# A change to a kernel

A Trainium2 kernel in Tile for eight cores. Each change is traced through the code before it is run; then its result is given, and at the end why.

## The inputs

From the reference program:

~~~python
kernel_name = 'mk_adj_preln_d4_adj_128_70de87'
~~~

The reference program's inputs, by name, type and shape, before any split over the cores:

~~~text
x: bfloat16 [64, 256, 128]
adj: bfloat16 [64, 256, 256]
L0_gnn_Wq: bfloat16 [128, 128]
L0_gnn_bq: bfloat16 [128]
L0_gnn_Wk: bfloat16 [128, 128]
L0_gnn_bk: bfloat16 [128]
L0_gnn_Wv: bfloat16 [128, 128]
L0_gnn_bv: bfloat16 [128]
L0_gnn_Wo: bfloat16 [128, 128]
L0_gnn_bo: bfloat16 [128]
L1_gnn_W_pre: bfloat16 [128, 128]
L1_gnn_a_snd: bfloat16 [128]
L1_gnn_a_rec: bfloat16 [128]
L2_gnn_W0: bfloat16 [128, 128]
L2_gnn_a_src0: bfloat16 [4, 32]
L2_gnn_a_dst0: bfloat16 [4, 32]
L2_gnn_W1: bfloat16 [128, 128]
L2_gnn_a_src1: bfloat16 [4, 32]
L2_gnn_a_dst1: bfloat16 [4, 32]
L3_gnn_W1: bfloat16 [256, 128]
L3_gnn_b1: bfloat16 [128]
L3_gnn_g1: bfloat16 [128]
L3_gnn_be1: bfloat16 [128]
L3_gnn_W2: bfloat16 [256, 128]
L3_gnn_b2: bfloat16 [128]
L3_gnn_g2: bfloat16 [128]
L3_gnn_be2: bfloat16 [128]
~~~

## The kernel

This version passes the check below. Parts that the changes do not touch are left out, as marked.

~~~python
import concourse.bass as bass
import concourse.tile as tile
from concourse import mybir
from concourse.masks import make_identity
A = mybir.ActivationFunctionType
O = mybir.AluOpType
AX = mybir.AxisListType
F = mybir.dt.float32
B = mybir.dt.bfloat16
NG = 8
R6, K21 = 6, 21
NT = 51
NE = NT * R6
NV = NE - 256
EP = R6 * K21
MASKV = -1e30
def input_shard_spec():
    s = (("core_a", "core_b", "hbm"), None, None)
    return {"x": s, "adj": s}
class Kern:
    def __init__(self, tc, ins, outs):
        self.tc, self.nc, self.ins, self.outs = tc, tc.nc, ins, outs
    def mm(self, out, lhsT, rhs, start=True, stop=True, **k):
        return self.nc.tensor.matmul(out, lhsT, rhs, start=start, stop=stop, **k)
    def after(self, ins, olds):
        for o in olds:
            self.tc.add_manual_dep(ins.ins, o.ins.name, mybir.DependencyInfo(mybir.DependencyClass.NoSync, mybir.DependencyReason.DATA), reason="act table order")
    def burst(self, pbs, evs):
        nc = self.nc
        last = None
        for pb in pbs:
            i = nc.scalar.activation(pb, pb, A.Gelu)
            if last is None:
                for e in evs:
                    self.tc.add_manual_dep(i.ins, e.ins.name, mybir.DependencyInfo(mybir.DependencyClass.Sync, mybir.DependencyReason.DATA), reason="gelu burst")
            else:
                self.after(i, [last])
            last = i
        self.after(nc.scalar.preload_act_table_set("natural_log_exp_and_others"), [last])
    def sm(self, dt=F):
        return self.pp.tile([128, 2048 // (4 if dt == F else 2)], dt, name="sm", tag="sm")
    def big(self):
        return self.pp2.tile([128, 2, 512], F, name="big", tag="big")
    def setup(self):
        nc, ins, cp = self.nc, self.ins, self.cp
        t = lambda n, shape, dt=B: cp.tile(shape, dt, name=n)
        scr = self.sp.tile([128, 2 * NT, 128], B, name="S")[:].rearrange("p a b -> p (a b)")
        used = [0]
        def tmpb(n):
            used[0] += n
            return scr[:, used[0] - n:used[0]]
        self.adjn = [None] * NG
        def ladj(g):
            self.adjn[g] = self.wp.tile([128, 2, 256], B, name="adjn", bufs=2)
            nc.sync.dma_start(out=self.adjn[g][:], in_=ins["adj"][g].rearrange("(p t) j -> p t j", t=2))
            (nc.sync if g else nc.scalar).dma_start(out=self.xin[:, g], in_=ins["x"][g].rearrange("(p t) d -> p t d", t=2))
        self.ladj = ladj
        ladj(0)
        self.idn = t("idn", [128, 128])
        make_identity(nc, self.idn[:])
        self.ones = t("ones", [128, 512])
        nc.vector.memset(self.ones[:], 1.0)
        self.iu = t("iu", [128, 128])
        nc.gpsimd.affine_select(out=self.iu[:], in_=self.ones[:, 0:128], compare_op=O.is_ge, fill=0.0, base=0, pattern=[[1, 128]], channel_multiplier=-1)
        self.epsc = t("epsc", [128, 1])
        nc.vector.memset(self.epsc[:], 1e-8)
        self.iota = t("iota", [128, NV], F)
        nc.gpsimd.iota(self.iota[:], pattern=[[1, NV]], base=1, channel_multiplier=0, allow_small_or_imprecise_dtypes=True)
        self.mhalf4 = t("mhalf", [128, 4], F)
        nc.vector.memset(self.mhalf4[:], -0.5)
        self.mhalf = self.mhalf4[:, 0:2]
        self.chk = t("chk", [128, NG, 52], F)
        self.chk2 = t("chk2", [128, 2, NG, 2], F)
        self.epsln = t("epsln", [128, 1], F)
        nc.vector.memset(self.epsln[:], 1e-5)
        self.x = [None] * NG
        self.st = [dict() for _ in range(NG)]
        nc.scalar.preload_act_table_set("natural_log_exp_and_others")
        W = {}
        for n in ("Wq", "Wk", "Wv", "Wo"):
            W[n] = tmpb(128)
            nc.sync.dma_start(out=W[n], in_=ins["L0_gnn_" + n][:, :])
        self.bqr = t("bqr", [1, 2, 2, 4, 32])
        nc.vector.memset(self.bqr[:], 0.0)
        for i, n in enumerate(("bq", "bk")):
            for q in range(2):
                nc.scalar.dma_start(out=self.bqr[:, i, q, :, 0:16], in_=ins["L0_gnn_" + n][:].rearrange("(o h q c) -> o q h c", o=1, q=2, c=16)[:, q])
        rows = {}
        def row(key):
            r = t("row" + key, [1, 128])
            nc.sync.dma_start(out=r[:], in_=ins[key][:].rearrange("(o c) -> o c", o=1))
            rows[key] = r
            return r
        def brow(key):
            a = ins[key]
            r = t("bc" + key, [128, 128]) if key[:8] in ("L3_gnn_g", "L3_gnn_b") else tmpb(128)
            src = a[:] if len(a.shape) == 1 else a[:, :].flatten()
            nc.sync.dma_start(out=r[:], in_=src.rearrange("(o c) -> o c", o=1).broadcast_to((128, 128)))
            return r
        self.bv, self.bo = row("L0_gnn_bv"), row("L0_gnn_bo")
        yield
        ps = self.sm(B)
        for i, n in enumerate(("Wq", "Wk", "Wv", "Wo")):
            nc.tensor.transpose(ps[:, i * 128:(i + 1) * 128], W[n], self.idn[:])
        self.wqk = t("wqk", [128, 2, 2, 4, 32])
# ... lines 106 to 118 left out
        self.l1w = t("l1w", [128, 130])
        nc.sync.dma_start(out=self.l1w[:, 0:128], in_=ins["L1_gnn_W_pre"][:, :])
        snd, rec = brow("L1_gnn_a_snd"), brow("L1_gnn_a_rec")
        self.l2w = [t(f"l2w{i}", [128, 136]) for i in range(2)]
        asrc, adst = [], []
        for i in range(2):
            nc.sync.dma_start(out=self.l2w[i][:, 0:128], in_=ins[f"L2_gnn_W{i}"][:, :])
            asrc.append(brow(f"L2_gnn_a_src{i}"))
            adst.append(brow(f"L2_gnn_a_dst{i}"))
        w1 = tmpb(256).rearrange("p (t o) -> p t o", t=2)
        nc.sync.dma_start(out=w1, in_=ins["L3_gnn_W1"][:, :].rearrange("(t p) o -> p t o", p=128))
        self.w2 = t("w2", [128, 2, 128])
        nc.sync.dma_start(out=self.w2[:], in_=ins["L3_gnn_W2"][:, :].rearrange("(t p) o -> p t o", p=128))
        b1 = row("L3_gnn_b1")
        self.b2 = row("L3_gnn_b2")
# ... lines 134 to 136 left out
        wa = t("wa", [128, 2], F)
        for i, v in enumerate((rec, snd)):
            nc.vector.tensor_tensor(out=tmp[:], in0=self.l1w[:, 0:128], in1=v[:], op=O.mult)
            nc.vector.tensor_reduce(out=wa[:, i:i + 1], in_=tmp[:], axis=AX.X, op=O.add)
# ... lines 141 to 145 left out
        for i in range(2):
            w4 = t(f"w4_{i}", [128, 2, 4], F)
            for q, v in enumerate((adst[i], asrc[i])):
                nc.vector.tensor_tensor(out=tmp[:], in0=self.l2w[i][:, 0:128], in1=v[:], op=O.mult)
                nc.vector.tensor_reduce(out=w4[:, q, :], in_=tmp[:].rearrange("p (h c) -> p h c", h=4), axis=AX.X, op=O.add)
# ... lines 151 to 157 left out
        cm = tmpb(12 * K21).rearrange("p (a b c) -> p a b c", a=2, b=6)
        nc.gpsimd.memset(cm, 1.0)
        nc.gpsimd.affine_select(out=cm, in_=cm, compare_op=O.is_equal, fill=0.0, base=0, pattern=[[0, 2], [-1, 6], [-6, K21]], channel_multiplier=1)
        self.cmask = t("cmask", [128, 12], F)
        nc.vector.tensor_reduce(out=self.cmask[:], in_=cm.rearrange("p a b c -> p (a b) c"), axis=AX.X, op=O.add)
# ... lines 163 to 176 left out
        self.be = t("be", [128, 17, 128])
        nc.gpsimd.affine_select(out=self.be[:], in_=self.be1[:, :].unsqueeze(1).broadcast_to((128, 17, 128)), compare_op=O.is_equal, fill=0.0, base=0, pattern=[[-1, 17], [0, 128]], channel_multiplier=1)
        self.rr = t("rr", [128, 17, 128])
        nc.gpsimd.memset(self.rr[:], 0.0)
        nc.gpsimd.affine_select(out=self.rr[:, :, 0:EP], in_=self.ones[:, 0:1].unsqueeze(2).broadcast_to((128, 17, EP)), compare_op=O.is_equal, fill=0.0, base=0, pattern=[[-6, 17], [0, K21], [-1, 6]], channel_multiplier=1)
        self.sdt = []
        for i in range(2):
# ... lines 184 to 187 left out
    def ln(self, x, g, dst, psum=False):
        nc, wp = self.nc, self.wp
        eng = nc.vector
        bst = wp.tile([128, 2, 6], F, name="bst", bufs=6)
        mv = wp.tile([128, 2, 2], F, name="mv", bufs=6)
        rs = wp.tile([128, 2], F, name="rs", bufs=6)
        for i in range(2):
            nc.vector.bn_stats(out=bst[:, i], in_=x[:, i])
            nc.vector.bn_aggr(out=mv[:, i], in_=bst[:, i])
        nc.gpsimd.tensor_scalar(out=rs[:], in0=mv[:, :, 1], scalar1=1e-5, scalar2=None, op0=O.add)
        nc.gpsimd.tensor_tensor(out=rs[:], in0=rs[:], in1=self.mhalf, op=O.pow)
        for i in range(2):
            eng.tensor_scalar(out=dst[:, i], in0=x[:, i], scalar1=mv[:, i, 0:1], scalar2=rs[:, i:i + 1], op0=O.subtract, op1=O.mult)
    def lnT(self, x, g, V=None):
        nc, wp = self.nc, self.wp
        hn = wp.tile([128, 2, 128], B, name="hn", bufs=3)
# ... lines 204 to 206 left out
        for i in range(2):
            nc.tensor.transpose(ps[:, i * 128:(i + 1) * 128], hn[:, i], self.idn[:])
        n = 256 if V is None else 332
        hT = (wp if V is None else self.gp).tile([128, n], B, name="hT" if V is None else "hT3", bufs=4)
        nc.any.tensor_scalar(out=hT[:, 0:256], in0=ps[:, 0:256], scalar1=0.0, scalar2=None, op0=O.max)
        if V is not None:
            pv = self.sm()
            for i in range(2):
                self.mm(pv[:, 0:NV], hn[:, i], V[:, i], start=i == 0, stop=i == 1)
            nc.scalar.activation(hT[:, 256:NE], pv[:, 0:NV], A.Relu)
            nc.gpsimd.memset(hT[:, NE:332], 0.0)
        yield
        return hT
    def prep(self, g):
        nc, gp, wp = self.nc, self.gp, self.wp
        s = self.st[g]
        if g:
            self.ladj(g)
        an = self.adjn[g]
        ax = gp.tile([128, 2, NE], B, name="ax", bufs=4)
        s["ax"] = ax
        ps = self.sm(B)
        for j in range(2):
            for i in range(2):
                nc.tensor.transpose(ps[:, j * 256 + i * 128:j * 256 + i * 128 + 128], an[:, i, j:256:2], self.idn[:])
        nc.vector.tensor_copy(out=ax[:, :, 0:256], in_=ps[:, 0:512].rearrange("p (t n) -> p t n", t=2))
        mt = wp.tile([128, 2, NE], B, name="mt", bufs=1)
        nc.vector.tensor_scalar(out=mt[:, :, 0:256], in0=ax[:, :, 0:256], scalar1=0.0, scalar2=None, op0=O.not_equal)
        b0 = wp.tile([128, 2, 256], B, name="b0")
        s["b0"] = b0
        nc.vector.tensor_scalar(out=b0[:], in0=ax[:, :, 0:256], scalar1=0.0, scalar2=MASKV, op0=O.is_equal, op1=O.mult)
        m12 = gp.tile([128, 2, 256], B, name="m12", bufs=3)
        s["m12"] = m12
        nc.vector.tensor_scalar(out=m12[:], in0=ax[:, :, 0:256], scalar1=0.0, scalar2=None, op0=O.is_gt)
        nc.gpsimd.affine_select(out=m12[:], in_=m12[:], compare_op=O.not_equal, fill=1.0, base=0, pattern=[[-128, 2], [1, 256]], channel_multiplier=-1)
        yield
        dg = self.sm()
        for i in range(2):
            for j in range(2):
                self.mm(dg[:, i:i + 1], mt[:, j, i * 128:(i + 1) * 128], self.ones[:, 0:1], start=j == 0, stop=j == 1)
        ov = wp.tile([128, 2], B, name="ov")
        dc = self.chk2[:, 0, g]
        nc.vector.tensor_copy(out=dc, in_=dg[:, 0:2])
        nc.vector.tensor_scalar(out=ov[:], in0=dc, scalar1=float(K21), scalar2=None, op0=O.is_gt)
        rk = self.sm()
        self.mm(rk[:, 0:1], self.iu[:], ov[:, 0:1])
        self.mm(rk[:, 1:2], self.ones[:, 0:128], ov[:, 0:1], stop=False)
        self.mm(rk[:, 1:2], self.iu[:], ov[:, 1:2], start=False)
        rm = self.chk2[:, 1, g]
        nc.vector.tensor_tensor(out=rm, in0=rk[:, 0:2], in1=ov[:], op=O.mult)
        V = gp.tile([128, 2, NV], B, name="V", bufs=4)
        s["V"] = V
        for i in range(2):
            nc.gpsimd.tensor_scalar(out=V[:, i], in0=self.iota[:], scalar1=rm[:, i:i + 1], scalar2=None, op0=O.is_equal)
        yield
        av = self.sm()
        for j in range(2):
            for i in range(2):
                self.mm(av[:, j * NV:(j + 1) * NV], an[:, i, j:256:2], V[:, i], start=i == 0, stop=i == 1)
        nc.vector.tensor_copy(out=ax[:, :, 256:NE], in_=av[:, 0:2 * NV].rearrange("p (t n) -> p t n", t=2))
        nc.vector.tensor_scalar(out=mt[:, :, 256:NE], in0=ax[:, :, 256:NE], scalar1=0.0, scalar2=None, op0=O.not_equal)
        vp = self.sm(B)
        for i in range(2):
            nc.tensor.transpose(vp[0:NV, i * 128:(i + 1) * 128], V[:, i], self.idn[:])
        vT = gp.tile([NV, 256], B, name="vT", bufs=5)
        s["vT"] = vT
        nc.any.tensor_copy(out=vT[:], in_=vp[0:NV, 0:256])
        yield
        pos = self.big()
        self.mm(pos[:, 0, 0:NE], self.iu[:], mt[:, 0])
        self.mm(pos[:, 1, 0:NE], self.ones[:, 0:128], mt[:, 0], stop=False)
        self.mm(pos[:, 1, 0:NE], self.iu[:], mt[:, 1], start=False)
        pm = gp.tile([128, 2, NE], B, name="pm", bufs=4)
        s["pm"] = pm
        nc.vector.tensor_tensor(out=pm[:], in0=pos[:, :, 0:NE], in1=mt[:], op=O.mult)
        nc.vector.tensor_scalar(out=pm[:, :, 256:NE], in0=pm[:, :, 256:NE], scalar1=float(K21), scalar2=None, op0=O.subtract)
        yield
    def layer0(self, g):
        nc, wp = self.nc, self.wp
# ... lines 286 to 288 left out
        qk = wp.tile([128, 2, 2, 256], B, name="qk", bufs=2)
        for w in range(2):
# ... lines 291 to 295 left out
            if w == 0:
                nc.any.tensor_copy(out=qk[:, w], in_=p[:].rearrange("p (a b) -> p a b", a=2))
            else:
                nc.any.tensor_copy(out=qk[:, w], in_=p[:].rearrange("p (a b) -> p a b", a=2))
        yield
# ... lines 301 to 309 left out
        for q in range(2):
            EW = wp.tile([128, 2, 2, 4, 256], B, name="EW", bufs=3)
            E, Wt = EW[:, 0], EW[:, 1]
            for j in range(2):
# ... lines 314 to 321 left out
                nc.scalar.activation(E[:, j].rearrange("p (a b) n -> p a (b n)", a=2), sc[:], A.Exp)
                nc.vector.tensor_tensor(out=Wt[:, j], in0=E[:, j], in1=s["ax"][:, j, 0:256].unsqueeze(1).broadcast_to((128, 4, 256)), op=O.mult)
            yield
            for i in range(2):
# ... lines 326 to 334 left out
        cx = wp.tile([128, 2, 128], B, name="cx")
# ... lines 336 to 339 left out
        cT = wp.tile([128, 256], B, name="cT")
        nc.any.tensor_copy(out=cT[:], in_=pt[:, 0:256])
        yield
        po = self.sm()
        for i in range(2):
            o = po[:, i * 128:(i + 1) * 128]
            self.mm(o, cT[:, i * 128:(i + 1) * 128], self.wvo[:, 1], stop=False)
            self.mm(o, self.ones[0:1, 0:128], self.bo[:], start=False)
        self.x[g] = self.gp.tile([128, 2, 128], F, name="x", bufs=5)
        nc.vector.tensor_tensor(out=self.x[g][:], in0=po[:, 0:256].rearrange("p (t d) -> p t d", t=2), in1=x0, op=O.add)
        yield
    def layer1(self, g):
        nc, wp = self.nc, self.wp
        s, x = self.st[g], self.x[g]
        hT = yield from self.lnT(x, g)
        pn = self.sm()
        nat = pn[:, 0:260].rearrange("p (t c) -> p t c", t=2)
        for i in range(2):
            self.mm(nat[:, i], hT[:, i * 128:(i + 1) * 128], self.l1w[:])
        pb = self.sm()
        self.mm(pb[:, 0:256], self.was[:], hT[:])
        es = self.chk[:, g, 16:18]
        cr = self.chk[:, g, 18:20]
        nc.scalar.activation(cr, nat[:, :, 128], A.Exp, scale=0.8)
        nc.scalar.activation(es, nat[:, :, 129], A.Exp)
        ab = wp.tile([128, 256], B, name="ab")
        eb = wp.tile([128, 256], B, name="eb")
        nc.scalar.activation(ab[:], pb[:, 0:256], A.Exp, scale=-0.8)
        nc.scalar.activation(eb[:], pb[:, 0:256], A.Exp)
        yield
        G = wp.tile([128, 2, 256], B, name="G1")
        for i in range(2):
            nc.vector.tensor_scalar(out=G[:, i], in0=ab[:], scalar1=cr[:, i:i + 1], scalar2=None, op0=O.max)
        Gm = G
        nc.vector.tensor_tensor(out=Gm[:], in0=G[:], in1=s["m12"][:], op=O.mult)
        zz = wp.tile([128, 256], B, name="zz", bufs=1)
        Z = wp.tile([128, 2], F, name="Z")
        for i in range(2):
            nc.vector.tensor_tensor_reduce(out=zz[:], in0=Gm[:, i], in1=eb[:], scale=1.0, scalar=0.0, op0=O.mult, op1=O.add, accum_out=Z[:, i:i + 1])
        yield
        rz = wp.tile([128, 2], F, name="rz")
        nc.vector.reciprocal(out=rz[:], in_=Z[:])
        hs = wp.tile([128, 2, 128], B, name="hs")
        nc.vector.tensor_tensor(out=hs[:], in0=nat[:, :, 0:128], in1=rz[:].unsqueeze(2).broadcast_to((128, 2, 128)), op=O.mult)
        po = self.sm()
        for i in range(2):
            for j in range(2):
                self.mm(po[:, i * 128:(i + 1) * 128], Gm[:, j, i * 128:(i + 1) * 128], hs[:, j], start=j == 0, stop=j == 1)
        for i in range(2):
            nc.vector.scalar_tensor_tensor(out=x[:, i], in0=po[:, i * 128:(i + 1) * 128], scalar=es[:, i:i + 1], in1=x[:, i], op0=O.mult, op1=O.add)
        yield
    def gat(self, g, l, hT):
        nc, wp = self.nc, self.wp
# ... lines 393 to 395 left out
        for i in range(2):
            self.mm(nat[:, i], hT[:, i * 128:(i + 1) * 128], self.l2w[l][:])
        pb = self.big()
        pbv = pb[:].rearrange("p a (b n) -> p (a b) n", b=2)
        for h in range(4):
            self.mm(pbv[:, h], self.ws[l][:, h], hT[:])
# ... lines 402 to 404 left out
        wh = wp.tile([128, 2, 4, 33], B, name="wh")
# ... lines 406 to 408 left out
        Ab = wp.tile([128, 4, 256], B, name="Ab", bufs=2)
        nc.scalar.activation(Ab[:], pbv, A.Exp, scale=0.8)
        Gm = []
        for j in range(2):
            yield
            G = wp.tile([128, 4, 256], B, name="G2", bufs=3)
            Gm.append(G)
            for h in range(4):
                nc.vector.tensor_scalar(out=G[:, h], in0=Ab[:, h], scalar1=bj[:, j, h:h + 1], scalar2=None, op0=O.max)
            nc.vector.tensor_tensor(out=G[:], in0=G[:], in1=s["m12"][:, j].unsqueeze(1).broadcast_to((128, 4, 256)), op=O.mult)
        yield
        po = self.sm()
# ... lines 421 to 426 left out
        rd = wp.tile([128, 8], F, name="rd2")
        nc.vector.reciprocal(out=rd[:], in_=pov[:, :, :, 32].rearrange("p t h -> p (t h)"))
        o = wp.tile([128, 8, 32], F, name="o2", bufs=1)
        nc.vector.tensor_tensor(out=o[:], in0=pov[:, :, :, 0:32].rearrange("p t h c -> p (t h) c"), in1=rd[:].unsqueeze(2).broadcast_to((128, 8, 32)), op=O.mult)
        yield
        e = wp.tile([128, 256], F, name="e2", bufs=1)
        of = o[:].rearrange("p a c -> p (a c)")
        nc.scalar.activation(e[:], of, A.Exp)
        nc.vector.tensor_scalar(out=e[:], in0=e[:], scalar1=1.0, scalar2=-1.0, op0=O.min, op1=O.add)
        H = wp.tile([128, 2, 128], B if l == 0 else F, name=f"H{l}", bufs=1)
        nc.vector.scalar_tensor_tensor(out=H[:].rearrange("p t d -> p (t d)"), in0=of, scalar=0.0, in1=e[:], op0=O.max, op1=O.add)
        return H
    def layer2(self, g):
        nc, wp = self.nc, self.wp
        x = self.x[g]
        hT = yield from self.lnT(x, g)
        H = yield from self.gat(g, 0, hT)
        ps = self.sm(B)
        for i in range(2):
            nc.tensor.transpose(ps[:, i * 128:(i + 1) * 128], H[:, i], self.idn[:])
        hT2 = wp.tile([128, 256], B, name="hT2")
        nc.any.tensor_copy(out=hT2[:], in_=ps[:, 0:256])
        H = yield from self.gat(g, 1, hT2)
        nc.vector.tensor_tensor(out=x[:], in0=x[:], in1=H[:], op=O.add)
    def l3a(self, g):
        nc, wp, gp = self.nc, self.wp, self.gp
        s, x = self.st[g], self.x[g]
        hT = yield from self.lnT(x, g, s["V"])
        s["hT"] = hT
        p = self.sm()
        for i in range(2):
            self.mm(p[:, i * 128:(i + 1) * 128], hT[:, i * 128:(i + 1) * 128], self.w1g[:, 0])
        cj = gp.tile([128, 2, 128], B, name="cj", bufs=3)
        nc.any.tensor_copy(out=cj[:], in_=p[:, 0:256].rearrange("p (t o) -> p t o", t=2))
        p = self.sm()
        for q in range(3):
            o = p[:, q * 128:(q + 1) * 128]
            self.mm(o, hT[:, 102 * q:102 * q + 128], self.w1g[:, 1], stop=False)
            self.mm(o, self.ones[0:1, 0:128], self.b1g[:], start=False)
        ci = gp.tile([128, 3, 128], B, name="ci", bufs=3)
        nc.any.tensor_copy(out=ci[:], in_=p[:, 0:384].rearrange("p (t o) -> p t o", t=3))
        s["cj"], s["ci"] = cj, ci
        yield
        pj = self.sm()
        self.mm(pj[:, 0:256], self.w1c[:, 0], hT[:, 0:256])
        pi = self.sm()
        self.mm(pi[:, 0:NE], self.w1c[:, 1], hT[:, 0:NE], stop=False)
        self.mm(pi[:, 0:NE], self.b1c[:], self.ones[0:1, 0:NE], start=False)
        cjT = wp.tile([128, 256], B, name="cjT")
        ciT = wp.tile([128, NE], B, name="ciT")
        nc.any.tensor_copy(out=cjT[:], in_=pj[:, 0:256])
        nc.any.tensor_copy(out=ciT[:], in_=pi[:, 0:NE])
        yield
        sj = wp.tile([128, 256], B, name="sj", bufs=1)
        si = wp.tile([128, NE], B, name="si", bufs=1)
# ... lines 482 to 484 left out
        for j in range(2):
            js = slice(j * 128, (j + 1) * 128)
            self.mm(vr[:, j, 0:NE], cjT[:, js], ciT[:], stop=False)
            self.mm(vr[:, j, 0:NE], sj[:, js], self.ones[:, 0:NE], start=False, stop=False)
            self.mm(vr[:, j, 0:NE], self.ones[:, 0:128], si[:], start=False)
        yield
        v = wp.tile([128, 2, NE], F, name="var", bufs=1)
        nc.scalar.activation(v[:], vr[:, :, 0:NE], A.Relu, scale=2.0 / 128)
        nc.scalar.activation(v[:], v[:], A.Ln, bias=self.epsln[:])
        ra = gp.tile([128, 2, NT, 2, 6], B, name="ra", bufs=3)
        s["ra"] = ra
        for j in range(2):
            nc.scalar.activation(ra[:, j, :, 0], v[:, j].rearrange("p (t c) -> p t c", c=6), A.Exp, scale=-0.5)
        nc.gpsimd.tensor_copy(out=ra[:, :, :, 1].rearrange("p j t c -> p (j t) c"), in_=s["ax"][:].rearrange("p j (t c) -> p (j t) c", c=6))
    def build_s(self, g):
        nc = self.nc
        s = self.st[g]
        S = self.sp.tile([128, 2 * NT, 128], B, name="S")
        s["S"] = S
        pm = s["pm"][:].rearrange("p j (t c) -> p (j t) c", c=6)
        nc.vector.tensor_scalar(out=S[:, :, EP:128], in0=pm[:, :, 0:2], scalar1=1000.0, scalar2=None, op0=O.is_equal)
        for k in range(K21):
            if k % 3 == 0:
                yield
            (nc.gpsimd if k % 7 == 5 else nc.vector).tensor_scalar(out=S[:, :, 6 * k:6 * k + 6], in0=pm, scalar1=float(k + 1), scalar2=None, op0=O.is_equal)
    def l3b(self, g):
        nc, wp = self.nc, self.wp
        s, x = self.st[g], self.x[g]
        Sf = s["S"][:].rearrange("p (j t) c -> p j t c", j=2)
        ex = self.big()
        for t in range(NT):
# ... lines 516 to 521 left out
        ea = wp.tile([128, 52, 2, 6], B, name="ea")
        for b, n in ((0, 26), (1, 25)):
            nc.vector.tensor_tensor(out=ea[:, 26 * b:26 * b + n].rearrange("p t a c -> p t (a c)"), in0=ex[:, b, 0:12 * n].rearrange("p (t c) -> p t c", c=12), in1=self.cmask[:].unsqueeze(1).broadcast_to((128, n, 12)), op=O.mult)
        rs = wp.tile([128, NT], F, name="rse")
        nc.vector.tensor_reduce(out=rs[:], in_=ea[:, 0:NT, 0], axis=AX.X, op=O.add)
        sd = wp.tile([128, NT], F, name="sde")
        nc.vector.tensor_scalar(out=sd[:], in0=rs[:], scalar1=1e-30, scalar2=None, op0=O.max)
        sdb = wp.tile([128, NT], B, name="sdb")
        with nc.allow_low_precision(reason="bf16 beta term"):
            nc.vector.reciprocal(out=sdb[:], in_=sd[:])
        pt = self.sm(B)
        for q in range(3):
            nc.tensor.transpose(pt[0:17, q * 128:q * 128 + 128], sdb[:, 17 * q:17 * q + 17], self.idn[:])
        sdT = self.sdt[g % 2]
        nc.any.tensor_copy(out=sdT[0:17], in_=pt[0:17, 0:384].rearrange("p (q e) -> p q e", q=3))
        groups = [(17 * q + 8 * h, 8, 1) for q in range(3) for h in range(2)] + [(16, 3, 17)]
        pbs, evs = [], []
        for g0, n, stp in groups:
            yield
            pre = self.big()
            prv = pre[:].rearrange("p a (b o) -> p (a b) o", o=128)
            for b in range(0, n, 4):
                q = g0 // 17
                if stp == 1:
                    self.mm(prv[:, b:b + 4], sdT[:, q], self.be[:, g0 % 17 + b:g0 % 17 + b + 4], stop=False)
                for u in range(b, min(b + 4, n)):
                    t = g0 + u * stp
                    o = prv[:, u]
                    if stp > 1:
                        self.mm(o, sdT[:, t // 17], self.be[:, t % 17], stop=False)
                    self.mm(o, self.rr[:, t % 17], s["ci"][:, t // 17], start=False, stop=False)
                    for j in range(2):
                        self.mm(o, Sf[:, j, t], s["cj"][:, j], start=False, stop=j == 1 and (stp > 1 or u == b + 3))
            pb = Sf[:, 0, g0:g0 + (n - 1) * stp + 1:stp]
            evs.append(nc.vector.tensor_tensor(out=pb, in0=prv[:, 0:n], in1=rs[:, g0:g0 + (n - 1) * stp + 1:stp].unsqueeze(2).broadcast_to((128, n, 128)), op=O.mult))
            pbs.append(pb)
        yield
        with self.tc.high_priority(offset=3000):
            self.burst(pbs, evs)
        yield
        ag = self.sm()
        for pb, (g0, n, stp) in zip(pbs, groups):
            for u in range(n):
                t = g0 + u * stp
                self.mm(ag[:, 6 * t:6 * t + 6], Sf[:, 0, t], ea[:, t, 1])
        aT = wp.tile([128, NE], B, name="aT")
        nc.any.tensor_copy(out=aT[:], in_=ag[:, 0:NE])
        pw = self.sm()
        self.mm(pw[0:NV, 0:128], aT[:, 256:NE], self.w2[:, 1])
        aw = wp.tile([NV, 128], B, name="aw")
        nc.any.tensor_copy(out=aw[:], in_=pw[0:NV, 0:128])
        pu = self.sm()
        for i in range(2):
# ... lines 575 to 577 left out
            self.mm(o, aT[:, n], self.w2[:, 1], start=False, stop=False)
            self.mm(o, s["vT"][:, n], aw[:], start=False, stop=False)
            self.mm(o, self.ones[0:1, 0:128], self.b2[:], start=False)
        yield
        u = pu[:, 0:256].rearrange("p (t d) -> p t d", t=2)
        y = wp.tile([128, 2, 128], F, name="y", bufs=1)
        self.ln(u, g, y, True)
        nc.gpsimd.tensor_tensor(out=x[:], in0=x[:], in1=self.be2[:].unsqueeze(1).broadcast_to((128, 2, 128)), op=O.add)
        nc.gpsimd.tensor_tensor(out=y[:], in0=y[:], in1=self.g2[:].unsqueeze(1).broadcast_to((128, 2, 128)), op=O.mult)
        nc.vector.tensor_tensor(out=self.res[:, g], in0=y[:], in1=x[:], op=O.add)
        if g % 2:
            i = g // 2
            e = self.every[i]
            inc = self.cc.remote_dma_broadcast_einops(e[:], self.res[:, 2 * i:2 * i + 2].rearrange("p g t d -> p (g t d)"), remote_sem=self.cc.sems[i], repeat="R p f -> S p R f")
            self.cc.wait_inc(self.cc.sems[i], inc, acquire=[e[:]])
            o = self.outs[0].rearrange("(r g) (p t) d -> g p r (t d)", g=NG, t=2)
            for k in range(2):
                nc.sync.dma_start(out=o[2 * i + k], in_=e[:, :, 256 * k:256 * k + 256])
    def verdict(self):
        nc, cp = self.nc, self.cp
        t = lambda n, shape, dt=F: cp.tile(shape, dt, name=n)
        c = self.chk[:].rearrange("p g c -> p (g c)")
        d = self.chk2[:].rearrange("p a g c -> p a (g c)")
        m = t("vm", [128, NG * 52])
        lim = t("vl", [128, 3])
        nc.vector.tensor_scalar(out=m[:], in0=c, scalar1=1e-14, scalar2=None, op0=O.is_gt)
        nc.vector.scalar_tensor_tensor(out=m[:], in0=c, scalar=1e14, in1=m[:], op0=O.is_lt, op1=O.mult)
        nc.vector.tensor_reduce(out=lim[:, 0:1], in_=m[:], axis=AX.X, op=O.min)
        for i, mx in ((0, 2.0 * K21), (1, float(NV))):
            nc.vector.tensor_scalar(out=m[:, 0:16], in0=d[:, i], scalar1=mx + 0.5, scalar2=None, op0=O.is_lt)
            nc.vector.tensor_reduce(out=lim[:, i + 1:i + 2], in_=m[:, 0:16], axis=AX.X, op=O.min)
        bad = t("vb", [128, 2], B)
        w = t("vw", [128, 1])
        nc.vector.tensor_reduce(out=w[:], in_=lim[:], axis=AX.X, op=O.min)
        nc.vector.tensor_scalar(out=bad[:], in0=w[:].broadcast_to((128, 2)), scalar1=0.5, scalar2=None, op0=O.is_lt)
        inc = self.cc.remote_dma_broadcast_einops(self.fall[:], bad[:], remote_sem=self.cc.sems[4], repeat="R p f -> S p R f")
        self.cc.wait_inc(self.cc.sems[4], inc, acquire=[self.fall[:]])
        fb = t("vfb", [128, 1], B)
        nc.vector.tensor_reduce(out=fb[:], in_=self.fall[:].rearrange("p a b -> p (a b)"), axis=AX.X, op=O.max)
        p = self.sm()
        self.mm(p[0:1, 0:1], self.ones[:, 0:1], fb[:])
        self.flag = t("vf", [1, 1], mybir.dt.int32)
        nc.vector.tensor_copy(out=self.flag[:], in_=p[0:1, 0:1])
    def done(self, gen):
        while True:
            try:
                next(gen)
            except StopIteration as e:
                return e.value
    def safe_exp(self, y, E):
        nc, wp = self.nc, self.wp
        nm = wp.tile([128, 1], F, name="s_nm")
        nc.vector.tensor_reduce(out=nm[:], in_=y, axis=AX.X, op=O.max)
        nc.vector.tensor_scalar(out=nm[:], in0=nm[:], scalar1=-1.0, scalar2=None, op0=O.mult)
        se = wp.tile([128, 1], F, name="s_se")
        nc.scalar.activation(E, y, A.Exp, bias=nm[:], accum_out=se[:])
        return se
    def flip(self, E):
        nc, wp = self.nc, self.wp
        p = self.sm(B)
        for j in range(2):
            nc.tensor.transpose(p[:, j * 128:(j + 1) * 128], E[:, j * 128:(j + 1) * 128], self.idn[:])
        o = wp.tile([128, 256], B, name="s_flip")
        nc.any.tensor_copy(out=o[:], in_=p[:, 0:256])
        return o
    def leaky(self, z, c, bias):
        nc, wp = self.nc, self.wp
        y = wp.tile([128, 256], F, name="s_y")
        nc.vector.tensor_scalar(out=y[:], in0=z, scalar1=c, scalar2=None, op0=O.add)
        nc.vector.scalar_tensor_tensor(out=y[:], in0=y[:], scalar=0.2, in1=y[:], op0=O.mult, op1=O.max)
        nc.vector.tensor_tensor(out=y[:], in0=y[:], in1=bias, op=O.add)
        return y
    def safe_gat(self, l, hT, bN):
        nc, wp = self.nc, self.wp
# ... lines 652 to 655 left out
        wh = wp.tile([128, 2, 128], B, name="s_wh")
        nc.vector.tensor_copy(out=wh[:], in_=nat[:, :, 0:128])
        sn = wp.tile([128, 2, 4], F, name="s_sn")
        nc.vector.tensor_copy(out=sn[:], in_=nat[:, :, 132:136])
        o = wp.tile([128, 2, 128], F, name="s_o")
        for h in range(4):
            wr = wp.tile([128, 128], B, name="s_wr")
            nc.vector.tensor_scalar(out=wr[:], in0=self.ones[:, 0:128], scalar1=self.w4[l][:, 0, h:h + 1], scalar2=None, op0=O.mult)
            for i in range(2):
# ... lines 665 to 667 left out
                E = wp.tile([128, 256], B, name="s_E")
# ... lines 669 to 675 left out
        e = wp.tile([128, 256], F, name="s_e2")
        of = o[:].rearrange("p a c -> p (a c)")
# ... lines 678 to 680 left out
        H = wp.tile([128, 2, 128], B if l == 0 else F, name=f"s_H{l}")
        nc.vector.scalar_tensor_tensor(out=H[:].rearrange("p t d -> p (t d)"), in0=of, scalar=0.0, in1=e[:], op0=O.max, op1=O.add)
        return H
    def safe_graph(self, g):
        nc, wp, ins = self.nc, self.wp, self.ins
        an = wp.tile([128, 2, 256], B, name="s_an")
        nc.sync.dma_start(out=an[:], in_=ins["adj"][bass.ds(g, 1)].rearrange("o (t p) j -> p (o t) j", p=128))
        xb = wp.tile([128, 2, 128], B, name="s_xb")
        nc.sync.dma_start(out=xb[:], in_=ins["x"][bass.ds(g, 1)].rearrange("o (t p) d -> p (o t) d", p=128))
        ps = self.sm(B)
        for j in range(2):
            for i in range(2):
                nc.tensor.transpose(ps[:, j * 256 + i * 128:j * 256 + i * 128 + 128], an[:, i, j * 128:(j + 1) * 128], self.idn[:])
        aT = wp.tile([128, 2, 256], B, name="s_aT")
# ... lines 695 to 697 left out
        for src, n in ((an, "s_bN"), (aT, "s_bT")):
            b = wp.tile([128, 2, 256], B, name=n)
# ... lines 700 to 706 left out
        b0 = wp.tile([128, 2, 256], B, name="s_b0")
        nc.vector.tensor_scalar(out=b0[:], in0=an[:], scalar1=0.0, scalar2=-big, op0=O.is_equal, op1=O.mult)
        hT = self.done(self.lnT(xb, g))
        qk = wp.tile([128, 2, 2, 256], B, name="s_qk")
# ... lines 711 to 722 left out
        v = wp.tile([128, 2, 128], B, name="s_v")
        nc.vector.tensor_copy(out=v[:], in_=p[:, 0:256].rearrange("p (t c) -> p t c", t=2))
        cx = wp.tile([128, 2, 128], B, name="s_cx")
        for i in range(2):
            for h in range(8):
# ... lines 728 to 732 left out
                E = wp.tile([128, 256], B, name="s_E")
                se = self.safe_exp(sc[:, 0:256], E[:])
                Wt = wp.tile([128, 256], B, name="s_W")
                den = wp.tile([128, 1], F, name="s_den")
# ... lines 737 to 744 left out
        cT = wp.tile([128, 256], B, name="s_cT")
# ... lines 746 to 754 left out
        x = wp.tile([128, 2, 128], F, name="s_x")
# ... lines 756 to 761 left out
        er = wp.tile([128, 2], F, name="s_er")
        nc.vector.tensor_copy(out=er[:], in_=nat[:, :, 128])
        E1 = wp.tile([128, 2, 256], B, name="s_E1")
        hs = wp.tile([128, 2, 128], B, name="s_hs")
# ... lines 766 to 778 left out
        H = self.safe_gat(0, hT, bN)
# ... lines 780 to 782 left out
        h2 = wp.tile([128, 256], B, name="s_h2")
        nc.vector.tensor_copy(out=h2[:], in_=ps[:, 0:256])
        H = self.safe_gat(1, h2, bN)
# ... lines 786 to 792 left out
        mi = wp.tile([128, 2, 128], B, name="s_mi")
        nc.vector.tensor_copy(out=mi[:], in_=p[:, 0:256].rearrange("p (t d) -> p t d", t=2))
        nc.sync.dma_start(out=self.dmi.rearrange("(t p) d -> p t d", p=128), in_=mi[:])
        ag = self.agp.tile([128, 256], F, name="s_ag")
        for c in range(8):
            row = wp.tile([1, 32 * 128], B, name="s_row")
            nc.sync.dma_start(out=row[:], in_=self.dmi[32 * c:32 * c + 32, :].flatten().rearrange("(o f) -> o f", o=1))
            for s in range(8):
                ms = []
                for j in range(2):
# ... lines 803 to 806 left out
                    bst = wp.tile([128, 4, 6], F, name="s_bst")
                    mv = wp.tile([128, 4, 2], F, name="s_mv")
# ... lines 809 to 811 left out
                    rs = wp.tile([128, 4], F, name="s_rs")
                    nc.gpsimd.tensor_scalar(out=rs[:], in0=mv[:, :, 1], scalar1=1e-5, scalar2=None, op0=O.add)
                    nc.gpsimd.tensor_tensor(out=rs[:], in0=rs[:], in1=self.mhalf4[:], op=O.pow)
                    m = wp.tile([128, 4, 128], B, name=f"s_m{j}")
                    for u in range(4):
                        nc.vector.tensor_scalar(out=m[:, u], in0=prv[:, u], scalar1=mv[:, u, 0:1], scalar2=rs[:, u:u + 1], op0=O.subtract, op1=O.mult)
                    nc.vector.tensor_tensor(out=m[:], in0=m[:], in1=self.g1[:].unsqueeze(1).broadcast_to((128, 4, 128)), op=O.mult)
                    nc.vector.tensor_tensor(out=m[:], in0=m[:], in1=self.be1[:].unsqueeze(1).broadcast_to((128, 4, 128)), op=O.add)
                    nc.scalar.activation(m[:], m[:], A.Gelu)
                    ms.append(m)
                for u in range(4):
# ... lines 823 to 825 left out
        at = wp.tile([128, 256], B, name="s_at")
# ... lines 827 to 834 left out
        y = wp.tile([128, 2, 128], F, name="s_yy")
# ... lines 836 to 838 left out
        yb = wp.tile([128, 2, 128], B, name="s_yb")
        nc.vector.tensor_tensor(out=yb[:], in0=y[:], in1=x[:], op=O.add)
        nc.sync.dma_start(out=self.dres[bass.ds(g, 1)].rearrange("o (t p) d -> p (o t) d", p=128), in_=yb[:])
    def fallback(self):
        tc, nc = self.tc, self.nc
        self.dmi = nc.dram_tensor("slow_mi", [256, 128], B)
        self.dres = nc.dram_tensor("slow_res", [NG, 256, 128], B)
        bad = nc.values_load(self.flag[0:1, 0:1], min_val=0, max_val=128)
        with tc.If(bad > 0):
            with tc.sbuf_pool(name="slw", bufs=2) as self.wp, tc.psum_pool(name="slp", bufs=6) as self.pp, tc.psum_pool(name="sla", bufs=1) as self.agp:
                with tc.For_i(0, NG) as g:
                    self.safe_graph(g)
            nc.sync.dma_start(out=self.res[:], in_=self.dres.rearrange("g (p t) d -> p g t d", t=2))
            with tc.sbuf_pool(name="ep", bufs=1) as self.ep:
                self.gather()
    def gather(self):
        nc, tc = self.nc, self.tc
        NP = 4
        w = NG // NP
        every = [self.ep.tile([128, 8, w * 256], B, name=f"every{i}") for i in range(NP)]
        with tc.collective(replica_groups=[list(range(8))], shared_outs=[e[:] for e in every], sems=NP) as cc:
            for i in range(NP):
                cc.remote_dma_broadcast_einops(every[i][:], self.res[:, w * i:w * i + w].rearrange("p g t d -> p (g t d)"), remote_sem=cc.sems[i], repeat="R p f -> S p R f")
            for i in range(NP):
                cc.wait_inc(cc.sems[i], 16, acquire=[every[i][:]])
        o = self.outs[0].rearrange("(r g) (p t) d -> g p r (t d)", g=NG, t=2)
        for i in range(NP):
            for k in range(w):
                eng = nc.sync if k % 2 == 0 else nc.scalar
                eng.dma_start(out=o[w * i + k], in_=every[i][:, :, 256 * k:256 * k + 256])
    def run(self):
        tc, nc = self.tc, self.nc
        with tc.sbuf_pool(name="rp", bufs=1) as rp:
            self.xin = self.res = rp.tile([128, NG, 2, 128], B, name="xin")
            self.body()
    def drive(self, gens, gap, first):
        next(first)
        live, t, k = [first], 0, 0
        while live or k < len(gens):
            if k < len(gens) and t % gap == 0:
                live.append(gens[k])
                k += 1
            nxt = []
            for x in live:
                try:
                    next(x)
                    nxt.append(x)
                except StopIteration:
                    pass
            live = nxt
            t += 1
    def full(self, g):
        yield from self.prep(g)
        yield from self.layer0(g)
        yield from self.layer1(g)
        yield from self.layer2(g)
        if g == NG - 1:
            self.verdict()
        yield from self.l3a(g)
        yield from self.build_s(g)
        yield from self.l3b(g)
    def body(self):
        tc, nc = self.tc, self.nc
        with tc.sbuf_pool(name="cp", bufs=1) as self.cp:
            with tc.sbuf_pool(name="gp", bufs=1) as self.gp, \
                    tc.sbuf_pool(name="sp", bufs=2) as self.sp, tc.sbuf_pool(name="wp", bufs=2) as self.wp, \
                    tc.psum_pool(name="pp", bufs=4) as self.pp, tc.psum_pool(name="pp2", bufs=2) as self.pp2:
                every = [nc.dram_tensor(f"every{i}", [128, 8, 512], B) for i in range(4)]
                self.fall = self.cp.tile([128, 8, 2], B, name="fall")
                with tc.block(schedule_with_timeline_sim=True):
                    with tc.collective(replica_groups=[list(range(8))], shared_outs=[e[:] for e in every] + [self.fall[:]], sems=5) as cc:
                        self.cc, self.every = cc, every
                        self.drive([self.full(g) for g in range(NG)], 10, self.setup())
            self.fallback()
def kernel(tc, ins, outs):
    Kern(tc, ins, outs).run()
~~~

## The check

Each version is built for the chip and then run in the instruction-level simulator with its race detector on. The run must end, and the outputs must be finite and agree with the reference within bounds. A version can fail by a data race, a semaphore race, a deadlock, NaN or inf, wrong values, a read of memory that it has not written, or a refusal by the build. The simulator fills memory that was never written with NaN and refuses most reads of bytes that still belong to an earlier tile. Tile gives a tile its slot at its first write; tiles of one tag take their slots in the order in which the code first writes them, while other ready work may be reordered; a deadlock over slots is found when the kernel is built. The race detector takes semaphore waits and drains, with what follows from them, as order. Queue order serves between TensorE's matmuls and transposes, except in the row-tile case below; on another engine it does not order a compute instruction's write after an earlier compute instruction's read, whatever the distance. It also counts as data races, when nothing orders them, two engines on one PSUM bank and 32-partition quadrant, reads included; two matmuls from different row tiles of one tiling mode into one bank and quadrant; and two Pool instructions in which different Q7 cores both read or both write the same 16 partitions, the cores being counted from each operand's start partition. A wait on an engine's compute instruction covers its earlier compute instructions. Most reads of SBUF or PSUM bytes last written under another tensor's name are refused, padding included.

## Change 1, to the kernel above

~~~diff
--- before.py
+++ after.py
@@ -9,6 +9,7 @@
 B = mybir.dt.bfloat16
 NG = 8
 R6, K21 = 6, 21
+PIECES = [(0, 1), (2, 3), (4, 5), (6,), (7,)]
 NT = 51
 NE = NT * R6
 NV = NE - 256
@@ -51,7 +52,7 @@
             return scr[:, used[0] - n:used[0]]
         self.adjn = [None] * NG
         def ladj(g):
-            self.adjn[g] = self.wp.tile([128, 2, 256], B, name="adjn", bufs=2)
+            self.adjn[g] = self.wp.tile([128, 2, 256], B, name="adjn", bufs=3)
             nc.sync.dma_start(out=self.adjn[g][:], in_=ins["adj"][g].rearrange("(p t) j -> p t j", t=2))
             (nc.sync if g else nc.scalar).dma_start(out=self.xin[:, g], in_=ins["x"][g].rearrange("(p t) d -> p t d", t=2))
         self.ladj = ladj
@@ -223,7 +224,7 @@
         if g:
             self.ladj(g)
         an = self.adjn[g]
-        ax = gp.tile([128, 2, NE], B, name="ax", bufs=4)
+        ax = gp.tile([128, 2, NE], B, name="ax", bufs=5)
         s["ax"] = ax
         ps = self.sm(B)
         for j in range(2):
@@ -235,7 +236,7 @@
         b0 = wp.tile([128, 2, 256], B, name="b0")
         s["b0"] = b0
         nc.vector.tensor_scalar(out=b0[:], in0=ax[:, :, 0:256], scalar1=0.0, scalar2=MASKV, op0=O.is_equal, op1=O.mult)
-        m12 = gp.tile([128, 2, 256], B, name="m12", bufs=3)
+        m12 = gp.tile([128, 2, 256], B, name="m12", bufs=5)
         s["m12"] = m12
         nc.vector.tensor_scalar(out=m12[:], in0=ax[:, :, 0:256], scalar1=0.0, scalar2=None, op0=O.is_gt)
         nc.gpsimd.affine_select(out=m12[:], in_=m12[:], compare_op=O.not_equal, fill=1.0, base=0, pattern=[[-128, 2], [1, 256]], channel_multiplier=-1)
@@ -254,7 +255,7 @@
         self.mm(rk[:, 1:2], self.iu[:], ov[:, 1:2], start=False)
         rm = self.chk2[:, 1, g]
         nc.vector.tensor_tensor(out=rm, in0=rk[:, 0:2], in1=ov[:], op=O.mult)
-        V = gp.tile([128, 2, NV], B, name="V", bufs=4)
+        V = gp.tile([128, 2, NV], B, name="V", bufs=6)
         s["V"] = V
         for i in range(2):
             nc.gpsimd.tensor_scalar(out=V[:, i], in0=self.iota[:], scalar1=rm[:, i:i + 1], scalar2=None, op0=O.is_equal)
@@ -268,7 +269,7 @@
         vp = self.sm(B)
         for i in range(2):
             nc.tensor.transpose(vp[0:NV, i * 128:(i + 1) * 128], V[:, i], self.idn[:])
-        vT = gp.tile([NV, 256], B, name="vT", bufs=5)
+        vT = gp.tile([NV, 256], B, name="vT", bufs=6)
         s["vT"] = vT
         nc.any.tensor_copy(out=vT[:], in_=vp[0:NV, 0:256])
         yield
@@ -276,7 +277,7 @@
         self.mm(pos[:, 0, 0:NE], self.iu[:], mt[:, 0])
         self.mm(pos[:, 1, 0:NE], self.ones[:, 0:128], mt[:, 0], stop=False)
         self.mm(pos[:, 1, 0:NE], self.iu[:], mt[:, 1], start=False)
-        pm = gp.tile([128, 2, NE], B, name="pm", bufs=4)
+        pm = gp.tile([128, 2, NE], B, name="pm", bufs=6)
         s["pm"] = pm
         nc.vector.tensor_tensor(out=pm[:], in0=pos[:, :, 0:NE], in1=mt[:], op=O.mult)
         nc.vector.tensor_scalar(out=pm[:, :, 256:NE], in0=pm[:, :, 256:NE], scalar1=float(K21), scalar2=None, op0=O.subtract)
@@ -345,7 +346,7 @@
             o = po[:, i * 128:(i + 1) * 128]
             self.mm(o, cT[:, i * 128:(i + 1) * 128], self.wvo[:, 1], stop=False)
             self.mm(o, self.ones[0:1, 0:128], self.bo[:], start=False)
-        self.x[g] = self.gp.tile([128, 2, 128], F, name="x", bufs=5)
+        self.x[g] = self.gp.tile([128, 2, 128], F, name="x", bufs=6)
         nc.vector.tensor_tensor(out=self.x[g][:], in0=po[:, 0:256].rearrange("p (t d) -> p t d", t=2), in1=x0, op=O.add)
         yield
     def layer1(self, g):
@@ -456,14 +457,14 @@
         p = self.sm()
         for i in range(2):
             self.mm(p[:, i * 128:(i + 1) * 128], hT[:, i * 128:(i + 1) * 128], self.w1g[:, 0])
-        cj = gp.tile([128, 2, 128], B, name="cj", bufs=3)
+        cj = gp.tile([128, 2, 128], B, name="cj", bufs=4)
         nc.any.tensor_copy(out=cj[:], in_=p[:, 0:256].rearrange("p (t o) -> p t o", t=2))
         p = self.sm()
         for q in range(3):
             o = p[:, q * 128:(q + 1) * 128]
             self.mm(o, hT[:, 102 * q:102 * q + 128], self.w1g[:, 1], stop=False)
             self.mm(o, self.ones[0:1, 0:128], self.b1g[:], start=False)
-        ci = gp.tile([128, 3, 128], B, name="ci", bufs=3)
+        ci = gp.tile([128, 3, 128], B, name="ci", bufs=4)
         nc.any.tensor_copy(out=ci[:], in_=p[:, 0:384].rearrange("p (t o) -> p t o", t=3))
         s["cj"], s["ci"] = cj, ci
         yield
@@ -506,7 +507,7 @@
         for k in range(K21):
             if k % 3 == 0:
                 yield
-            (nc.gpsimd if k % 7 == 5 else nc.vector).tensor_scalar(out=S[:, :, 6 * k:6 * k + 6], in0=pm, scalar1=float(k + 1), scalar2=None, op0=O.is_equal)
+            (nc.gpsimd if k % 7 in (2, 5) else nc.vector).tensor_scalar(out=S[:, :, 6 * k:6 * k + 6], in0=pm, scalar1=float(k + 1), scalar2=None, op0=O.is_equal)
     def l3b(self, g):
         nc, wp = self.nc, self.wp
         s, x = self.st[g], self.x[g]
@@ -535,7 +536,7 @@
         sdT = self.sdt[g % 2]
         nc.any.tensor_copy(out=sdT[0:17], in_=pt[0:17, 0:384].rearrange("p (q e) -> p q e", q=3))
         groups = [(17 * q + 8 * h, 8, 1) for q in range(3) for h in range(2)] + [(16, 3, 17)]
-        pbs, evs = [], []
+        pbs, evs, last = [], [], g == NG - 1
         for g0, n, stp in groups:
             yield
             pre = self.big()
@@ -555,9 +556,12 @@
             pb = Sf[:, 0, g0:g0 + (n - 1) * stp + 1:stp]
             evs.append(nc.vector.tensor_tensor(out=pb, in0=prv[:, 0:n], in1=rs[:, g0:g0 + (n - 1) * stp + 1:stp].unsqueeze(2).broadcast_to((128, n, 128)), op=O.mult))
             pbs.append(pb)
-        yield
-        with self.tc.high_priority(offset=3000):
-            self.burst(pbs, evs)
+            if last:
+                nc.scalar.activation(pb, pb, A.Gelu)
+        yield
+        if not last:
+            with self.tc.high_priority(offset=3000):
+                self.burst(pbs, evs)
         yield
         ag = self.sm()
         for pb, (g0, n, stp) in zip(pbs, groups):
@@ -585,14 +589,15 @@
         nc.gpsimd.tensor_tensor(out=x[:], in0=x[:], in1=self.be2[:].unsqueeze(1).broadcast_to((128, 2, 128)), op=O.add)
         nc.gpsimd.tensor_tensor(out=y[:], in0=y[:], in1=self.g2[:].unsqueeze(1).broadcast_to((128, 2, 128)), op=O.mult)
         nc.vector.tensor_tensor(out=self.res[:, g], in0=y[:], in1=x[:], op=O.add)
-        if g % 2:
-            i = g // 2
+        for i, pc in enumerate(PIECES):
+            if g != pc[-1]:
+                continue
             e = self.every[i]
-            inc = self.cc.remote_dma_broadcast_einops(e[:], self.res[:, 2 * i:2 * i + 2].rearrange("p g t d -> p (g t d)"), remote_sem=self.cc.sems[i], repeat="R p f -> S p R f")
+            inc = self.cc.remote_dma_broadcast_einops(e[:], self.res[:, pc[0]:g + 1].rearrange("p g t d -> p (g t d)"), remote_sem=self.cc.sems[i], repeat="R p f -> S p R f")
             self.cc.wait_inc(self.cc.sems[i], inc, acquire=[e[:]])
             o = self.outs[0].rearrange("(r g) (p t) d -> g p r (t d)", g=NG, t=2)
-            for k in range(2):
-                nc.sync.dma_start(out=o[2 * i + k], in_=e[:, :, 256 * k:256 * k + 256])
+            for k, gg in enumerate(pc):
+                nc.sync.dma_start(out=o[gg], in_=e[:, :, 256 * k:256 * k + 256])
     def verdict(self):
         nc, cp = self.nc, self.cp
         t = lambda n, shape, dt=F: cp.tile(shape, dt, name=n)
@@ -610,8 +615,8 @@
         w = t("vw", [128, 1])
         nc.vector.tensor_reduce(out=w[:], in_=lim[:], axis=AX.X, op=O.min)
         nc.vector.tensor_scalar(out=bad[:], in0=w[:].broadcast_to((128, 2)), scalar1=0.5, scalar2=None, op0=O.is_lt)
-        inc = self.cc.remote_dma_broadcast_einops(self.fall[:], bad[:], remote_sem=self.cc.sems[4], repeat="R p f -> S p R f")
-        self.cc.wait_inc(self.cc.sems[4], inc, acquire=[self.fall[:]])
+        inc = self.cc.remote_dma_broadcast_einops(self.fall[:], bad[:], remote_sem=self.cc.sems[-1], repeat="R p f -> S p R f")
+        self.cc.wait_inc(self.cc.sems[-1], inc, acquire=[self.fall[:]])
         fb = t("vfb", [128, 1], B)
         nc.vector.tensor_reduce(out=fb[:], in_=self.fall[:].rearrange("p a b -> p (a b)"), axis=AX.X, op=O.max)
         p = self.sm()
@@ -903,12 +908,12 @@
             with tc.sbuf_pool(name="gp", bufs=1) as self.gp, \
                     tc.sbuf_pool(name="sp", bufs=2) as self.sp, tc.sbuf_pool(name="wp", bufs=2) as self.wp, \
                     tc.psum_pool(name="pp", bufs=4) as self.pp, tc.psum_pool(name="pp2", bufs=2) as self.pp2:
-                every = [nc.dram_tensor(f"every{i}", [128, 8, 512], B) for i in range(4)]
+                every = [nc.dram_tensor(f"every{i}", [128, 8, 256 * len(p)], B) for i, p in enumerate(PIECES)]
                 self.fall = self.cp.tile([128, 8, 2], B, name="fall")
                 with tc.block(schedule_with_timeline_sim=True):
-                    with tc.collective(replica_groups=[list(range(8))], shared_outs=[e[:] for e in every] + [self.fall[:]], sems=5) as cc:
+                    with tc.collective(replica_groups=[list(range(8))], shared_outs=[e[:] for e in every] + [self.fall[:]], sems=len(PIECES) + 1) as cc:
                         self.cc, self.every = cc, every
-                        self.drive([self.full(g) for g in range(NG)], 10, self.setup())
+                        self.drive([self.full(g) for g in range(NG)], 8, self.setup())
             self.fallback()
 def kernel(tc, ins, outs):
     Kern(tc, ins, outs).run()
~~~

### Trace

1. The diff in order.
 - `PIECES` is new: five tuples covering graphs 0 to 7.
 - `adjn` goes from 2 to 3 slots, `ax` 4 to 5, `m12` 3 to 5, `V` 4 to 6, `vT` 5 to 6, `pm` 4 to 6, `x` 5 to 6, `cj` and `ci` 3 to 4.
 - `build_s` gives GpSimd `k % 7 in (2, 5)`: k = 2, 5, 9, 12, 16, 19.
 - In `l3b`, graph 7 issues Gelu after each group and skips `burst`.
 - The broadcast loop runs over `PIECES`; `every` gets five DRAM tensors of 256 or 512 columns.
 - `sems` becomes 6; the verdict takes `sems[-1]`.
 - The `drive` gap goes from 10 to 8.

2. Space. Growth per partition is adjn 1024, ax 1224, m12 2048, V 400, vT 512, pm 2448, x 1024, cj 512, ci 768: 9960 bytes before padding. The printed parts give: rp 4096; gp 6120+5120+1200+3072+7344+6144+2656+2048+3072+7344 = 44120; sp 2×26112 = 52224; wp about 75000, with EW alone 24576. The cp pool is roughly 25000. That is about 200 KB, plus tiles in omitted lines of layer0, gat and setup. The Trainium skill's SBUF page puts usable space near 208 KiB (212992 bytes). The exact total cannot be formed; the printed part leaves roughly 12 KB for unseen tiles. This stays a residual risk.

3. Ticks of `full` on the printed lines, with L the yields of layer0 (about 6 there, partly left out). On the printed lines prep has 4 yields, layer1 has 1+3, layer2 has 1+4+4, l3a has 4, build_s has 7 (k = 0, 3, ..., 18). In l3b there are 7 group yields, one before the burst, one before `ag`, and one before `u`. So on the printed lines layer1 starts at 4+L, layer2 at 8+L, l3a at 17+L. On the same lines S is first written at 21+L, l3b starts at 28+L, `ag` is at 37+L and the last use of `x` at 38+L.

4. Does gap 8 outrun any enlarged tag? Graph g+n first writes 8n ticks after g.
 - `ax`: tick 0 to 21+L, about 28; reuse at 40.
 - `m12`: tick 0 to 15+L, about 22; reuse at 40.
 - `V`: 1 to 17+L; reuse at 49.
 - `vT`: 2 to 37+L, about 44; reuse at 50.
 - `pm`: 3 to 28+L, about 35; reuse at 51.
 - `x`: 3+L to 38+L, a span of 35; reuse after 48.
 - `cj`, `ci`: 18+L to 35+L, a span of 17; reuse after 32.
 - `adjn`: 0 to 2; reuse at 24.
 By these counts each earlier tile's last access is traced before the tile that takes its slot.

5. Tags not enlarged. `ra` has 3 slots: 21+L to 28+L, 7 ticks against 24. `hT3` has 4: 17+L to 37+L, 20 ticks against 32. `b0` has 2 slots: reuse at 16, and its last use in layer0 is by about 12. `mt` has one slot: ticks 0 to 3 against 8. `ea` has 2: 28+L to 37+L, 9 against 16. `o2`, `e2`, `H0`, `H1`, with one slot, are used around 12+L to 18+L, while the next graph begins at 20+L. EW has 3 slots and two uses per graph, both inside layer0.

6. The tight one is `S`, with 2 slots. Written from s0 = 21+L; the last reads are `self.mm(ag[:, 6 * t:6 * t + 6], Sf[:, 0, t], ea[:, t, 1])` after 7+7+1+1 = 16 yields on the printed lines. Graph g+2 writes its S exactly 2×8 = 16 ticks later, so the same tick. Which is traced first? `live` keeps older generators ahead and appends new ones, so g's `ag` precedes g+2's `S[:, :, EP:128]` write. Lines 516 to 521 are left out; a yield there would shift this. Even so, g's `ag` needs nothing from g+2's S, so a waiting first write closes no cycle by itself. Setup takes the first S slot, g0 the second, g1 the first again; setup's scratch ends with setup.

7. PSUM slots: `sm` 4 and `big` 2. Long-lived tiles such as `pn` in layer1 span two yields. `pn` is released by `hs`, which needs `Z`, from `pb` and `m12`; no later `sm` tile of its own graph but `pb` stands between. So a later `sm` waiting on it closes no visible cycle, at gap 10 or 8. In l3b, each `pre` is written and read within one stretch. The `nat` and `vr` allocations are in omitted lines and are not judged.

8. GpSimd in `build_s`: output S and input `pm` are in SBUF, bf16, with an immediate scalar, the same form already used at k % 7 == 5. No PSUM is touched. Every such instruction starts at partition 0, so core k keeps its own 16 partitions, and the columns `6k:6k+6` are disjoint. The neighbouring vector writes touch other columns; the matmuls reading S get Tile's semaphores. Columns 0 to 125 plus EP:128 are all still written for every t.

9. Graph 7's Gelu. `nc.scalar.activation(pb, pb, A.Gelu)` follows the vector write of `pb`; Tile orders that write before it, and `ag` after it. Do later groups still read those columns? Groups cover t = 0–7, 8–15, 17–24, 25–32, 34–41, 42–49 and {16, 33, 50}, all disjoint. So in-place Gelu harms no later `mm(o, Sf[:, j, t], ...)`.

10. The activation table. `burst` contained the manual Sync waits on `evs` and the closing preload; graph 7 loses both. The `evs` waits only delayed the first Gelu; the data dependency on each `pb` remains. Could Gelu run under the wrong set, for instance after graph 6's preload of the exp/log set? Graph 6's burst itself issues Gelu with no preload of a Gelu set, so loads come automatically. The Trainium skill's ScalarE page says that a back-end pass puts a load before each activation that needs one. After graph 7's Gelu only copies remain in the main part; the fallback's Exp gets its own load. Extra loads cost time only. Graph 6's manual edges name only its own instructions, so no cycle arises with graph 7.

11. Broadcast pieces. At g = 1, i = 0: `res[:, 0:2]`, 512 columns into every0 [128, 8, 512]. At g = 5, i = 2: `res[:, 4:6]`. At g = 6, i = 3: `res[:, 6:7]`, 256 columns into [128, 8, 256]. At g = 7, i = 4: `res[:, 7:8]` into every4. Outputs: k = 0 and 1 write `o[gg]` from `256 * k`; all of o[0] to o[7] are written once. Each out-DMA follows `wait_inc(..., acquire=[e[:]])`. Graph 7's later writes touch `res[:, 7]` only, not graph 6's source.

12. Semaphores: `len(PIECES) + 1` = 6; pieces use indices 0 to 4, the verdict index 5 through `[-1]`. No two transfers share one, and `inc` comes from each call. All cores run the same order. The type of `cc.sems` is not printed; a Python sequence accepts -1. `shared_outs` iterates all five `every` plus `fall`. The fallback's `gather` keeps its own four tiles, collective and sems.

13. Names: `last` is set before the group loop; `i` and `k` in the new loop shadow nothing read later. `PIECES` is module level, and `p` in the comprehension is local.

14. Weighing: no certain fault. The riskiest new access is g+2's first S write against g's `ag` reads, closed on the printed lines by 16 ticks against 16 yields with older generators stepped first. Next is SBUF growth of 9960 bytes before padding, with unseen tiles uncounted. The forecast is a pass; a build refusal over space or a slot deadlock are the remaining ways to fail.

Verdict before the run: it passes the check (chance of passing: 77 in 100).

### Result

The version passed the check.

## Why change 1 passed

A near version deadlocked:

~~~text
concourse.bass_interp.DeadlockException: Deadlock detected!
Tile S_2892 (needed by I-3003, InstTensorScalarPtr from kernel.py::510) is waiting for a slot of tag 'S' (without tag= or offset=, a tile's tag is its name) of pool 'sp' (bufs=2); all of that tag's slots are held by S_1644, S_2165.
Tile adjn_2201 (needed by I-2202, InstDMACopy from kernel.py::56) is waiting for a slot of tag 'adjn' (without tag= or offset=, a tile's tag is its name) of pool 'wp' (bufs=2); all of that tag's slots are held by adjn_1231, adjn_1680.
[cut]
~~~

From that version to this one:

~~~diff
--- before.py
+++ after.py
@@ -53,5 +53,5 @@
         self.adjn = [None] * NG
         def ladj(g):
-            self.adjn[g] = self.wp.tile([128, 2, 256], B, name="adjn", bufs=2)
+            self.adjn[g] = self.wp.tile([128, 2, 256], B, name="adjn", bufs=3)
             nc.sync.dma_start(out=self.adjn[g][:], in_=ins["adj"][g].rearrange("(p t) j -> p t j", t=2))
             (nc.sync if g else nc.scalar).dma_start(out=self.xin[:, g], in_=ins["x"][g].rearrange("(p t) d -> p t d", t=2))
@@ -225,5 +225,5 @@
             self.ladj(g)
         an = self.adjn[g]
-        ax = gp.tile([128, 2, NE], B, name="ax", bufs=4)
+        ax = gp.tile([128, 2, NE], B, name="ax", bufs=5)
         s["ax"] = ax
         ps = self.sm(B)
@@ -237,5 +237,5 @@
         s["b0"] = b0
         nc.vector.tensor_scalar(out=b0[:], in0=ax[:, :, 0:256], scalar1=0.0, scalar2=MASKV, op0=O.is_equal, op1=O.mult)
-        m12 = gp.tile([128, 2, 256], B, name="m12", bufs=3)
+        m12 = gp.tile([128, 2, 256], B, name="m12", bufs=5)
         s["m12"] = m12
         nc.vector.tensor_scalar(out=m12[:], in0=ax[:, :, 0:256], scalar1=0.0, scalar2=None, op0=O.is_gt)
@@ -256,5 +256,5 @@
         rm = self.chk2[:, 1, g]
         nc.vector.tensor_tensor(out=rm, in0=rk[:, 0:2], in1=ov[:], op=O.mult)
-        V = gp.tile([128, 2, NV], B, name="V", bufs=4)
+        V = gp.tile([128, 2, NV], B, name="V", bufs=6)
         s["V"] = V
         for i in range(2):
@@ -270,5 +270,5 @@
         for i in range(2):
             nc.tensor.transpose(vp[0:NV, i * 128:(i + 1) * 128], V[:, i], self.idn[:])
-        vT = gp.tile([NV, 256], B, name="vT", bufs=5)
+        vT = gp.tile([NV, 256], B, name="vT", bufs=6)
         s["vT"] = vT
         nc.any.tensor_copy(out=vT[:], in_=vp[0:NV, 0:256])
@@ -278,5 +278,5 @@
         self.mm(pos[:, 1, 0:NE], self.ones[:, 0:128], mt[:, 0], stop=False)
         self.mm(pos[:, 1, 0:NE], self.iu[:], mt[:, 1], start=False)
-        pm = gp.tile([128, 2, NE], B, name="pm", bufs=4)
+        pm = gp.tile([128, 2, NE], B, name="pm", bufs=6)
         s["pm"] = pm
         nc.vector.tensor_tensor(out=pm[:], in0=pos[:, :, 0:NE], in1=mt[:], op=O.mult)
@@ -347,5 +347,5 @@
             self.mm(o, cT[:, i * 128:(i + 1) * 128], self.wvo[:, 1], stop=False)
             self.mm(o, self.ones[0:1, 0:128], self.bo[:], start=False)
-        self.x[g] = self.gp.tile([128, 2, 128], F, name="x", bufs=5)
+        self.x[g] = self.gp.tile([128, 2, 128], F, name="x", bufs=6)
         nc.vector.tensor_tensor(out=self.x[g][:], in0=po[:, 0:256].rearrange("p (t d) -> p t d", t=2), in1=x0, op=O.add)
         yield
@@ -458,5 +458,5 @@
         for i in range(2):
             self.mm(p[:, i * 128:(i + 1) * 128], hT[:, i * 128:(i + 1) * 128], self.w1g[:, 0])
-        cj = gp.tile([128, 2, 128], B, name="cj", bufs=3)
+        cj = gp.tile([128, 2, 128], B, name="cj", bufs=4)
         nc.any.tensor_copy(out=cj[:], in_=p[:, 0:256].rearrange("p (t o) -> p t o", t=2))
         p = self.sm()
@@ -465,5 +465,5 @@
             self.mm(o, hT[:, 102 * q:102 * q + 128], self.w1g[:, 1], stop=False)
             self.mm(o, self.ones[0:1, 0:128], self.b1g[:], start=False)
-        ci = gp.tile([128, 3, 128], B, name="ci", bufs=3)
+        ci = gp.tile([128, 3, 128], B, name="ci", bufs=4)
         nc.any.tensor_copy(out=ci[:], in_=p[:, 0:384].rearrange("p (t o) -> p t o", t=3))
         s["cj"], s["ci"] = cj, ci
~~~

The change starts a graph every 8 rounds instead of 10, through `self.drive([self.full(g) for g in range(NG)], 8, self.setup())`, so more graphs are alive at once. It could most easily have broken where a later graph's tile needs a slot whose holder is released only by work that itself waits on slots.

The near version shows this. Its message names two waits: `S_2892` for a slot of `sp` held by `S_1644` and `S_2165`, and `adjn_2201` for one of two slots held by `adjn_1231` and `adjn_1680`. The rest is cut, so the full cycle is not shown. `S` keeps 2 slots in both versions; the differing lines are only slot counts of `adjn`, `ax`, `m12`, `V`, `vT`, `pm`, `x`, `cj` and `ci`. The rule, from Tile's slot behaviour: a tag's first writes go in code order, so one first write that waits holds back later ones of its tag.

With `bufs=3` for `adjn`, and `pm`, `V`, `vT`, `x` at 6, `ax`, `m12` at 5 and `cj`, `ci` at 4, the next graphs can write their tiles while earlier graphs still hold theirs, and the wait for `S` ends. Which of the nine counts is indispensable is not run; `adjn` is the one the message names.

On a chip. No chip run of this version is shown, and a pass in the simulator leaves that open.

The trace in hindsight. The forecast was right. Step 4 decided it, comparing each enlarged tag's life with its reuse, though it used trace order and did not ask why the old counts fail at gap 8; by its own spans `adjn` with 2 slots (reuse at 16, last use at 2) would look safe, yet the near version waits there, while `vT` with 5 slots (reuse at 42, last use at 37+L, about 44) would not look safe.

Step 3's counts hold on the printed lines: `ag` is at 37+L, after 9 yields from 28+L, and the last use of `x` is one yield later, at 38+L. Step 6's "7+7+1+1 = 16" agrees, and is correct only with no yield in the left-out lines of `l3b`, as that step says.

Step 2's total left unseen tiles uncounted; the pass settles that space suffices, and that sends with `sems[-1]` build and run.

To carry over. When a change starts pipelined graphs closer together, check every tag's slot count against the number of graphs that then hold a tile of it at once, including short-lived tiles such as `adjn`, because first writes of a tag wait in code order.
